# A change to a kernel

A Trainium2 kernel in raw Bass. Each change is traced through the code before it is run; then its result is given, and at the end why.

## The inputs

From the reference program:

~~~python
kernel_name = 'mk_seq_preln_d1_jaxref_r8_30298d'
_drawn_inputs = setup_inputs
def setup_inputs(seed: int=0):
    np.random.seed(seed)
    _w = jnp.asarray
    def _L0_attn_setup():
        import jax, jax.numpy as jnp
        import numpy as np
        D_MODEL = 128
        N_HEADS = 16
        D_HEAD = D_MODEL // N_HEADS
        B, L = (2, 256)
        key = jax.random.key(seed)
        ks = jax.random.split(key, 9)
        s = 1.0 / np.sqrt(D_MODEL)
        inp = {'x': jax.random.normal(ks[0], (B, L, D_MODEL), dtype=jnp.float32)}
        for i, name in enumerate(['wq', 'wk', 'wv', 'wo']):
            inp[name + '_w'] = jax.random.normal(ks[1 + 2 * i], (D_MODEL, D_MODEL), dtype=jnp.float32) * s
            inp[name + '_b'] = jax.random.normal(ks[2 + 2 * i], (D_MODEL,), dtype=jnp.float32) * 0.01
        return inp
    _L0_attn_in = _L0_attn_setup()
    def _L0_ffn_setup():
        import jax, jax.numpy as jnp
        import numpy as np
        NUM_EXPERTS = 8
        TOP_K = 2
        key = jax.random.key(seed)
        ks = jax.random.split(key, 6)
        B, S, D, H, E = (4, 128, 128, 256, NUM_EXPERTS)
        x = jax.random.normal(ks[0], (B, S, D), dtype=jnp.float32)
        Wg = jax.random.normal(ks[1], (D, E), dtype=jnp.float32) * 0.02
        W1 = jax.random.normal(ks[2], (E, D, H), dtype=jnp.float32) * 0.02
        b1 = jax.random.normal(ks[3], (E, H), dtype=jnp.float32) * 0.02
        W2 = jax.random.normal(ks[4], (E, H, D), dtype=jnp.float32) * 0.02
        b2 = jax.random.normal(ks[5], (E, D), dtype=jnp.float32) * 0.02
        return {'x': x, 'Wg': Wg, 'W1': W1, 'b1': b1, 'W2': W2, 'b2': b2}
    _L0_ffn_in = _L0_ffn_setup()
    _d = {'L0_attn_x': _L0_attn_in['x'], 'L0_attn_wq_w': _L0_attn_in['wq_w'], 'L0_attn_wq_b': _L0_attn_in['wq_b'], 'L0_attn_wk_w': _L0_attn_in['wk_w'], 'L0_attn_wk_b': _L0_attn_in['wk_b'], 'L0_attn_wv_w': _L0_attn_in['wv_w'], 'L0_attn_wv_b': _L0_attn_in['wv_b'], 'L0_attn_wo_w': _L0_attn_in['wo_w'], 'L0_attn_wo_b': _L0_attn_in['wo_b'], 'L0_ffn_Wg': _L0_ffn_in['Wg'], 'L0_ffn_W1': _L0_ffn_in['W1'], 'L0_ffn_b1': _L0_ffn_in['b1'], 'L0_ffn_W2': _L0_ffn_in['W2'], 'L0_ffn_b2': _L0_ffn_in['b2']}
    _x0 = _d['L0_attn_x']
    _d['L0_attn_x'] = jax.random.normal(jax.random.fold_in(jax.random.key(seed), 1), (8, 512, 128), dtype=_x0.dtype)
    del _x0
    return _d
def setup_inputs(seed=0):
    import zlib
    import numpy as np
    out = dict(_drawn_inputs(seed))
    spreads = {}
    factors = {'L0_attn_wq_b': 5.877,
     'L0_attn_wk_b': 8.0,
     'L0_attn_wv_b': 8.0,
     'L0_attn_wo_b': 200.0,
     'L0_ffn_Wg': 21.42,
     'L0_ffn_W1': 24.238,
     'L0_ffn_b1': 178.831,
     'L0_ffn_W2': 8.0,
     'L0_ffn_b2': 200.0}
    for name, (base, spread) in spreads.items():
        noise = np.random.default_rng([zlib.crc32(name.encode()), seed]).standard_normal(out[name].shape)
        drawn = base * np.exp(spread * noise) if base else spread * noise
        out[name] = jnp.asarray(drawn.astype(out[name].dtype))
    for name, factor in factors.items():
        out[name] = (out[name] * factor).astype(out[name].dtype)
    return out
~~~

## The kernel

This version passes the check below. Parts that the changes do not touch are left out, as marked.

~~~python
from contextlib import ExitStack
import concourse.bass as bass
from concourse import mybir
ALU = mybir.AluOpType
ACT = mybir.ActivationFunctionType
AX_X = mybir.AxisListType.X
F32 = mybir.dt.float32
BF16 = mybir.dt.bfloat16
I32 = mybir.dt.int32
U32 = mybir.dt.uint32
P = 128
HEADS = 16
DH = P // HEADS
EPS = 1e-5
def wait(eng, sem, value, most=None):
    if isinstance(value, int):
        value = value if most is None else min(value, most)
        if value <= 0:
            return
    eng.wait_ge(sem, value)
# ... lines 21 to 26 left out
def preln_linear_attention_moe(nc, x, w_qkv, b_qkvo, w_o, w_gate, w1, b1, w2, b2, out):
    B, L, D = x.shape
    E, _, H = w1.shape
    T = L // P
    N = B * T
    TOKENS = N * P
# ... lines 33 to 54 stand in the diff
    AHEAD = [range(0, T), range(T, 3 * T), range(3 * T, N)]
    assert D == P and T == 4 and H == HC * P
    with ExitStack() as ctx:
        def sb(name, shape, dt=F32):
            return ctx.enter_context(nc.sbuf_tensor(name, shape, dt))
# ... lines 60 to 76 stand in the diff
        bias_high = sb("bias_high", [P, 4 * D], BF16)
# ... lines 78 to 89 left out
        x_sb = sb("x_sb", [P, N * D])
# ... lines 91 to 97 left out
        back = sb("back", [P, N * K * D])
# ... lines 99 to 111 left out
        rows = sb("rows", [P, N, K, ROW])
# ... lines 113 to 118 left out
        top = sb("top", [P, T, E])
        top_i = sb("top_i", [P, T, E], U32)
        pick = sb("pick", [P, T, K, E])
# ... lines 122 to 147 stand in the diff
        hT = sb("hT", [P, W, HC, P])
        y_sb = sb("y_sb", [P, G, D])
        ps = ctx.enter_context(nc.psum_tensor("ps", [P, 8, 512], F32))
# ... lines 151 to 155 left out
        ps_T1 = ps[:, 6, 0:P]
        ps_qT = ps[:, 6, P:2 * P]
        ps_oT = ps[:, 6, 2 * P:3 * P]
# ... lines 159 to 166 stand in the diff
        ps_lg_last = ps[:, 1, 2 * D:2 * D + T * E].rearrange("p (t e) -> p t e", t=T)
# ... lines 168 to 175 stand in the diff
        eps_done, first_done = sem("eps_done"), sem("first_done")
        stats_raw, stats_done, log1_done, rstd_done, norm_done = sem("stats_raw"), sem("stats_done"), sem("log1_done"), sem("rstd_done"), sem("norm_done")
        xn_done, T1_done, xnT_done = sem("xn_done"), sem("T1_done"), sem("xnT_done")
        qkv_mm, qkv_done, qT_mm, qT_done = sem("qkv_mm"), sem("qkv_done"), sem("qT_mm"), sem("qT_done")
        outer_pool, outer_dve, run_done, kv_done, state_done = sem("outer_pool"), sem("outer_dve"), sem("run_done"), sem("kv_done"), sem("state_done")
        prod_done, o_done, oT_mm, oT_done = sem("prod_done"), sem("o_done"), sem("oT_mm"), sem("oT_done")
# ... lines 182 to 186 left out
        rows_done, T2_done, xn2T_done, lg_mm = sem("rows_done"), sem("T2_done"), sem("xn2T_done"), sem("lg_mm")
        gmax_done, shift_done, exp_done, gsum_done = sem("gmax_done"), sem("shift_done"), sem("exp_done"), sem("gsum_done")
        expert_done, grec_done, top_done, topi_done = sem("expert_done"), sem("grec_done"), sem("top_done"), sem("topi_done")
# ... lines 190 to 202 stand in the diff
        def tile(g):
# ... lines 204 to 213 stand in the diff
            return ap.rearrange("p (h a) -> p h a", h=HEADS)
        def bcast(ap):
# ... lines 216 to 224 stand in the diff
        def read(engine, numbers, most):
            return nc.values_load_multi_w_load_instructions(
                numbers, engines=[engine], min_val=0, max_val=most,
                skip_runtime_bounds_check_because="the table's steps bound them")[1]
        def block_step(stages, k):
            for lag, stage in stages:
                if 0 <= k - lag < BLOCKS:
# ... lines 232 to 239 stand in the diff
                return sp.dma_start(x_sb[:, b * T * D:(b + 1) * T * D].rearrange("p (t d) -> p t d", t=T), x_t[b])
            load_x(0).then_inc(x_in[0], 16)
            sp.dma_start(wqkv_sb[:, :], w_qkv).then_inc(w_qkv_in, 16)
# ... lines 243 to 247 left out
            sp.dma_start(w1_sb[:, :].rearrange("d (e h) -> d e h", e=E), w1.rearrange("e d h -> d e h")).then_inc(w_ffn, 16)
            sp.dma_start(b1_col[:, :], b1).then_inc(w_ffn, 16)
            for c in range(HC):
# ... lines 251 to 286 stand in the diff
            pool.wait_ge(fills, 1)
            pool.affine_select(out=ident[:, :], in_=ident[:, :], compare_op=ALU.not_equal, fill=1.0,
                               base=0, pattern=[[-1, P]], channel_multiplier=1).then_inc(ident_done, 1)
            pool.wait_ge(fills, N_FILLS)
            pool.affine_select(out=causal[:, :], in_=causal[:, :], compare_op=ALU.is_ge, fill=0.0,
                               base=0, pattern=[[1, P]], channel_multiplier=-1).then_inc(masks_done, 1)
            hm = heads(headmask[:, :])
            pool.affine_select(out=hm, in_=hm, compare_op=ALU.is_ge, fill=0.0,
                               base=0, pattern=[[-DH, HEADS], [0, DH]], channel_multiplier=1).then_inc(masks_done, 1)
            pool.affine_select(out=earlier[:, :], in_=earlier[:, :], compare_op=ALU.is_ge, fill=0.0,
                               base=-1, pattern=[[1, P]], channel_multiplier=-1).then_inc(consts, 1)
            pool.wait_ge(masks_done, 2)
            pool.affine_select(out=hm, in_=hm, compare_op=ALU.is_ge, fill=0.0,
# ... lines 300 to 311 stand in the diff
                wait(pool, qkv_done, g + 1)
                wait(pool, run_done, g + 1 - OUTER_RING)
                k = heads(qkv[:, g % QKV_RING, D:2 * D]).unsqueeze(2).to_broadcast([P, HEADS, DH, DH])
                v = heads(qkv[:, g % QKV_RING, 2 * D:3 * D]).unsqueeze(3).to_broadcast([P, HEADS, DH, DH])
# ... lines 316 to 327 stand in the diff
                wait(pool, chosen_done, g + 1)
# ... lines 329 to 333 left out
            def b2_split(g):
# ... lines 335 to 344 left out
                elif g == 9:
# ... lines 346 to 349 left out
                    pool.tensor_copy(b2_parts[32:33, :], b2_middle[32:33, :]).then_inc(b2_done, 1)
# ... lines 351 to 371 stand in the diff
            for part in range(3):
                act.dma_start(bias_bc[32 * part:32 * part + 1, :], b_qkvo.rearrange("(one n) -> one n", one=1)).then_inc(bias_in, 16)
# ... lines 374 to 399 left out
            def shift2_out(g):
                wait(act, rstd2_done, g + 1)
                act.activation(norm2[:, g, 1:2], mean2[:, g:g + 1], ACT.Identity, scale=norm2[:, g, 0:1]).then_inc(norm2_done, 1)
            def chosen(g):
# ... lines 404 to 413 stand in the diff
                wait(act, T1_done, g + 1 - RING)
                act.activation(xn[:, g % RING, :], tile(g), ACT.Identity, bias=norm[:, g, 1:2],
# ... lines 416 to 458 left out
            def xn2T_out(g):
                wait(act, T2_done, g + 1)
                wait(act, lg_mm, g + 1 - RING)
# ... lines 462 to 468 stand in the diff
            def xT_out(n):
# ... lines 470 to 521 left out
            xn2T_out(N - 2)
# ... lines 523 to 534 stand in the diff
            dve.memset(eps[:, :], EPS).then_inc(eps_done, 1)
            dve.memset(ident[:, :], 0.0).then_inc(fills, 1)
# ... lines 537 to 543 stand in the diff
            dve.memset(picked[:, 0, T, :], 0.0).then_inc(before_done, 1)
# ... lines 545 to 613 left out
            def softmax_end(g):
                if g % T < T - 1:
                    return
                b = g // T
                wait(dve, exp_done, b + 1)
                wait(dve, chosen_done, T * b)
                for u in range(T):
                    dve.max(top[:, u, :], expd[:, u, :]).then_inc(top_done, 1)
                dve.tensor_reduce(gsum[:, :], expd[:, :, :], AX_X, ALU.add).then_inc(gsum_done, 1)
                for u in range(T):
                    wait(dve, top_done, T * b + u + 1)
                    apart(dve)
                    dve.max_index(top_i[:, u, :], top[:, u, :], expd[:, u, :]).then_inc(topi_done, 1)
                wait(dve, topi_done, g + 1)
                wait(dve, expert_done, 1)
                if g + STATE_AFTER < N - 2:
                    wait(dve, kv_done, states(g + STATE_AFTER))
                numbers_e = ps_expert if g + STATE_AFTER < N - 2 else expert_no[:, :]
                dve.tensor_tensor(pick[:, :, :, :], top_i[:, :, 0:K].unsqueeze(3).to_broadcast([P, T, K, E]),
                                  numbers_e.unsqueeze(1).unsqueeze(1).to_broadcast([P, T, K, E]),
                                  ALU.is_equal).then_inc(pick_done, 1)
                wait(dve, gsum_done, b + 1)
                dve.reciprocal(grec[:, :], gsum[:, :]).then_inc(grec_done, 1)
                wait(dve, pick_done, b + 1)
                with nc.allow_low_precision("zero or one is exact in bfloat16"):
                    dve.tensor_reduce(picked[:, b, 0:T, :], pick[:, :, :, :].rearrange("p t k e -> p t e k"),
                                      AX_X, ALU.add).then_inc(picked_done, 1)
# ... lines 641 to 647 stand in the diff
                    return
# ... lines 649 to 669 left out
            mean1_out(2)
# ... lines 671 to 677 stand in the diff
                nonlocal steps
# ... lines 679 to 752 stand in the diff
            def w1_out(n):
                if n == 0:
                    dve.wait_ge(w_ffn, (2 + HC) * 16)
                wait(dve, h_mm, n + 1 - W)
# ... lines 757 to 764 stand in the diff
            for s in range(-2, N):
# ... lines 766 to 775 stand in the diff
# ... lines 776 to 779 left out
# ... lines 780 to 800 stand in the diff
# ... lines 801 to 873 left out
            def rank(g):
                if g % T < T - 1:
# ... lines 876 to 882 stand in the diff
                wait(pe, placeof_done, b)
                pe.matmul(ps_place, earlier[:, :], picked[:, b, 0:T, :], start=True, stop=False, skip_group_check=True)
                for u in range(T - 1):
# ... lines 886 to 894 stand in the diff
                    pe.matmul(ps[:, 2, 0:P], ident[:, :], ident[:, :], start=True, stop=True)
            pe.wait_ge(ident_done, 1)
            unread(9)
# ... lines 898 to 910 stand in the diff
# ... lines 911 to 989 left out
# ... lines 990 to 1001 stand in the diff
# ... lines 1002 to 1011 left out
            rank(N - T - 1)
# ... lines 1013 to 1022 stand in the diff
# ... lines 1023 to 1044 left out
~~~

## The check

Each version is built for the chip and then run in the instruction-level simulator with its race detector on. The run must end, and the outputs must be finite and agree with the reference within bounds. A version can fail by a data race, a semaphore race, a deadlock, NaN or inf, wrong values, a read of memory that it has not written, or a refusal by the build. The simulator fills memory that was never written with NaN and refuses most reads of bytes that still belong to an earlier tile. The race detector takes semaphore waits and drains, with what follows from them, as order. Queue order serves between TensorE's matmuls and transposes, except in the row-tile case below; on another engine it does not order a compute instruction's write after an earlier compute instruction's read, whatever the distance. It also counts as data races, when nothing orders them, two engines on one PSUM bank and 32-partition quadrant, reads included; two matmuls from different row tiles of one tiling mode into one bank and quadrant; and two Pool instructions in which different Q7 cores both read or both write the same 16 partitions, the cores being counted from each operand's start partition. A wait on an engine's compute instruction covers its earlier compute instructions. Most reads of SBUF or PSUM bytes last written under another tensor's name are refused, padding included.

## Change 1, to the kernel above

~~~diff
--- before.py
+++ after.py
@@ -33,22 +33,22 @@
     HC = H // P
     OUTER = D * DH
     K = 2
-    ROW = D + 2
-    REGION = TOKENS + P
+    ROW = D + 1
+    EARLY = 5
+    OFFSET = EARLY * L + 2 * P
+    REGION = TOKENS + 4 * P
     PAD_BLOCK = E * REGION
-    NOWHERE = K * TOKENS
     G = 16
     W = 4
     READ = 8
     STATE_AFTER = 7
-    BLOCKS = (K * TOKENS + E * (P - 1)) // P
-    EARLY = 5
-    FIRST = (K * EARLY * L - E * (P - 1)) // P
-    FIRST -= FIRST % READ
-    REST = BLOCKS - FIRST
-    GROUPS = (B - 2, B - 1, B)
-    QE = len(GROUPS) * E
-    CLOSING = [(b * T, T) for b in range(B - 1)] + [((B - 1) * T + u, T // 2) for u in range(0, T, T // 2)]
+    FIRST = (K * EARLY * L + E * (P - 1)) // P + 1
+    REST = (K * (B - EARLY) * L + E * (P - 1)) // P
+    BLOCKS = FIRST + REST
+    SIZE = (FIRST, REST)
+    QE = (EARLY * E, (B - EARLY) * E)
+    BEHIND = 10
+    CLOSING = [(b * T, T) for b in range(B - 1)] + [((B - 1) * T, T // 2), (N - 2, 1), (N - 1, 1)]
     RING = 4
     OUTER_RING = 4
     QKV_RING = 3 * T
@@ -60,17 +60,19 @@
         def sem(name):
             return ctx.enter_context(nc.semaphore(name))
         dispatched = nc.dram_tensor("dispatched", [PAD_BLOCK + P, ROW], F32, kind="Internal").ap()
-        returned = nc.dram_tensor("returned", [K * TOKENS, D], F32, kind="Internal").ap()
+        results = nc.dram_tensor("results", [PAD_BLOCK + P, D], F32, kind="Internal").ap()
         ident = sb("ident", [P, P])
         causal = sb("causal", [P, P])
         earlier = sb("earlier", [P, P], BF16)
         ones = sb("ones", [P, P], BF16)
         headmask = sb("headmask", [P, P])
         expert_no = sb("expert_no", [P, E])
-        region_of = sb("region_of", [1, QE])
-        region_h = sb("region_h", [P, E], BF16)
-        block_no = sb("block_no", [1, BLOCKS])
-        block_row = sb("block_row", [1, BLOCKS])
+        region_of = [sb(f"region_of{i}", [P, m]) for i, m in enumerate(QE)]
+        region_h = sb("region_h", [P, 2, E], BF16)
+        block_no = sb("block_no", [P, 1])
+        block_row = sb("block_row", [P, 1])
+        expert_step = sb("expert_step", [P, QE[0]])
+        one_row = sb("one_row", [P, QE[0]])
         padding = sb("padding", [P, ROW])
         wqkv_sb = sb("wqkv_sb", [P, 3 * D])
         bias_bc = sb("bias_bc", [P, 4 * D])
@@ -122,26 +124,22 @@
         picked = sb("picked", [P, B + 1, T + 1, E], BF16)
         place_of = sb("place_of", [P, T, K, E])
         slot = sb("slot", [P, N * K], I32)
-        cnt_i = sb("cnt_i", [1, QE], I32)
-        expert_step = sb("expert_step", [1, QE])
-        end_row = sb("end_row", [1, E], I32)
-        one_row = sb("one_row", [1, QE])
-        n_full = sb("n_full", [1, E])
-        end_full = sb("end_full", [1, E])
-        end_first = sb("end_first", [1, E + 1])
-        taken = sb("taken", [1, QE + E])
-        n_rest = sb("n_rest", [1, QE])
-        end_rest = sb("end_rest", [1, QE])
-        start_row = sb("start_row", [1, QE + 1])
-        jump = [sb(f"jump{i}", [1, m]) for i, m in enumerate((E, QE))]
-        past = [sb("past0", [1, FIRST, E])[:, :, :], bias_bc[0:1, 0:REST * QE // 2].bitcast(BF16).rearrange("p (m e) -> p m e", m=REST)]
-        skipped = [sb("skipped0", [1, FIRST, E])[:, :, :], sb("skipped1", [1, REST, QE])[:, :, :]]
-        row_f = [sb(f"row_f{i}", [1, m]) for i, m in enumerate((FIRST, REST))]
-        expert_f = [sb(f"expert_f{i}", [1, m]) for i, m in enumerate((FIRST, REST))]
-        row_at = [sb(f"row_at{i}", [1, m], I32) for i, m in enumerate((FIRST, REST))]
-        w1_at = [sb(f"w1_at{i}", [1, m], I32) for i, m in enumerate((FIRST, REST))]
-        b1_at = [sb(f"b1_at{i}", [1, m], I32) for i, m in enumerate((FIRST, REST))]
-        w2_at = [sb(f"w2_at{i}", [1, m], I32) for i, m in enumerate((FIRST, REST))]
+        end_row = sb("end_row", [1, 2, E], I32)
+        cnt_i = [sb(f"cnt_i{i}", [P, m], I32) for i, m in enumerate(QE)]
+        taken = [sb(f"taken{i}", [P, E + m]) for i, m in enumerate(QE)]
+        n_of = [sb(f"n_of{i}", [P, m]) for i, m in enumerate(QE)]
+        end_of = [sb(f"end_of{i}", [P, m]) for i, m in enumerate(QE)]
+        start_row = [sb(f"start_row{i}", [P, m + 1]) for i, m in enumerate(QE)]
+        jump = [sb(f"jump{i}", [P, m]) for i, m in enumerate(QE)]
+        steps_past = [sb(f"steps_past{i}", [P, m]) for i, m in enumerate(QE)]
+        rows_past = [sb(f"rows_past{i}", [P, m]) for i, m in enumerate(QE)]
+        expert_f = [sb(f"expert_f{i}", [P, 1]) for i in range(2)]
+        row_sum = [sb(f"row_sum{i}", [P, 1]) for i in range(2)]
+        row_f = [sb(f"row_f{i}", [P, 1]) for i in range(2)]
+        row_at = [sb(f"row_at{i}", [1, m], I32) for i, m in enumerate(SIZE)]
+        w1_at = [sb(f"w1_at{i}", [1, m], I32) for i, m in enumerate(SIZE)]
+        b1_at = [sb(f"b1_at{i}", [1, m], I32) for i, m in enumerate(SIZE)]
+        w2_at = [sb(f"w2_at{i}", [1, m], I32) for i, m in enumerate(SIZE)]
         xt = sb("xt", [P, G, ROW])
         xT = sb("xT", [P, W, P])
         w1_of = sb("w1_of", [P, W, H])
@@ -159,8 +157,8 @@
         ps_T2 = ps[:, 6, 3 * P:4 * P]
         ps_att = ps[:, 7, 0:P]
         ps_place = ps[:, 7, P:P + T * E].rearrange("p (t e) -> p t e", t=T)
-        ps_cnt = ps[0:1, 1, D + E:D + 2 * E]
-        ps_cnts = ps[0:1, 1, D + E:D + E + QE]
+        ps_cnt = [ps[:, 1, D + E:D + E + m] for m in QE]
+        ps_table = [ps[0:1, 6 + i, 0:2 * m].rearrange("p (two m) -> p two m", two=2) for i, m in enumerate(SIZE)]
         ps_qT_last = [ps[:, 0, 0:P], ps[:, 0, P:2 * P]]
         ps_att_last = [ps[:, 7, 0:P], ps[:, 5, 0:P], ps[:, 4, 0:P], ps[:, 5, 0:P]]
         ps_T2_last = [ps[:, 2, 0:P], ps[:, 3, 0:P]]
@@ -168,8 +166,8 @@
         ps_x = [ps[:, 2, 0:P], ps[:, 0, 0:P]]
         ps_h = [ps[:, 3 + u, 0:H] for u in range(2)]
         ps_y = [ps[:, 5 + u, 0:D] for u in range(2)]
-        passed, fills, ident_done, masks_done, ids_done, consts = (
-            sem("passed"), sem("fills"), sem("ident_done"), sem("masks_done"), sem("ids_done"), sem("consts"))
+        passed, fills, ident_done, masks_done, consts = (
+            sem("passed"), sem("fills"), sem("ident_done"), sem("masks_done"), sem("consts"))
         x_in = [sem(f"x_in{b}") for b in range(B)]
         w_qkv_in, w_o_in, w_g_in, w_ffn = sem("w_qkv_in"), sem("w_o_in"), sem("w_g_in"), sem("w_ffn")
         bias_in, bias_step, bias_done = sem("bias_in"), sem("bias_step"), sem("bias_done")
@@ -190,13 +188,14 @@
         chosen_done, pick_done, picked_done, before_done, place_mm = (
             sem("chosen_done"), sem("pick_done"), sem("picked_done"), sem("before_done"), sem("place_mm"))
         placeof_done, slot_done, dispatch_first, dispatch_rest = sem("placeof_done"), sem("slot_done"), sem("dispatch_first"), sem("dispatch_rest")
+        found_done, table_mm = sem("found_done"), sem("table_mm")
         cnt_mm, cnt_read, table_step, end_row_done, pads_done = sem("cnt_mm"), sem("cnt_read"), sem("table_step"), sem("end_row_done"), sem("pads_done")
         table_done = [sem("first_table_done"), sem("rest_table_done")]
         b2_in, b2_step, b2_done = sem("b2_in"), sem("b2_step"), sem("b2_done")
         xt_in = [sem(f"xt_in{t}") for t in range(G)]
         TX_done, xT_done, w1_done, h_mm, hT_done, y_mm, y_done = (
             sem("TX_done"), sem("xT_done"), sem("w1_done"), sem("h_mm"), sem("hT_done"), sem("y_mm"), sem("y_done"))
-        return_done = [sem(f"return_done{t}") for t in range(G)]
+        results_in = [sem(f"results_in{b}") for b in range(B)]
         back_in = [sem(f"back_in{u}") for u in range(len(CLOSING))]
         first_added, both_added = sem("first_added"), sem("both_added")
         stored = sem("stored")
@@ -204,10 +203,13 @@
             return x_sb[:, g * P:(g + 1) * P]
         def states(g):
             return (T - 1) * (g // T) + g % T if g >= 0 else 0
-        def returns(t, n):
-            return (n - t - 1) // G + 1 if n > t else 0
         def blocks_until(b):
-            return min((K * (b + 1) * L + E * (P - 1)) // P, BLOCKS)
+            first = b < EARLY
+            return (0 if first else FIRST) + (K * (b + 1 - (0 if first else EARLY)) * L + E * (P - 1)) // P
+        def batch_of(n):
+            return next(b for b in range(B) if b == B - 1 or n < blocks_until(b))
+        def blocks_of(b):
+            return sum(1 for n in range(BLOCKS) if batch_of(n) == b)
         def batches(g):
             return (g + 1) // T if g >= 0 else 0
         def heads(ap):
@@ -216,9 +218,9 @@
             return ap.partition_broadcast(P)
         x_t = x.rearrange("b (t p) d -> b p t d", p=P)
         out_t = out.rearrange("b (t p) d -> b p t d", p=P)
-        back_t = returned.rearrange("(b t p k) d -> b p t (k d)", b=B, t=T, k=K)
         N_FILLS = 6
-        N_CONSTS = 8
+        ADDED_AT = (48, 58, 68, 78)
+        N_CONSTS = 14
         block = ctx.enter_context(nc.Block())
         def apart(eng):
             eng.sem_inc(passed, 1)
@@ -232,8 +234,9 @@
                     stage(k - lag)
         def numbers(table, n):
             part, at = (0, n) if n < FIRST else (1, n - FIRST)
-            last = min(at + READ, (FIRST, REST)[part])
-            return part, table[part][0:1, at:last]
+            return part, table[part][0:1, at:min(at + READ, SIZE[part])]
+        def reads(n):
+            return (n if n < FIRST else n - FIRST) % READ == 0
         @block.sync
         def _(sp):
             def load_x(b):
@@ -251,36 +254,41 @@
                 sp.dma_start(w2_sb[:, c, :].rearrange("p (e d) -> p e d", e=E),
                              w2[:, c * P:(c + 1) * P, :].rearrange("e p d -> p e d")).then_inc(w_ffn, 16)
             sp.dma_start(b2_bc[:, :], bcast(b2)).then_inc(b2_in, 16)
-            sp.wait_ge(consts, N_CONSTS)
             sp.wait_ge(fills, N_FILLS)
             sp.dma_start(dispatched[PAD_BLOCK:PAD_BLOCK + P, :], padding[:, :]).then_inc(pads_done, 16)
             row_of = {}
+            result_row = {}
+            def pad_ends(i):
+                sp.wait_ge(end_row_done, i + 1)
+                for row in read(mybir.EngineType.SP, end_row[0:1, i, 0:E], PAD_BLOCK):
+                    sp.dma_start(dispatched[bass.ds(row, P), :], padding[:, :]).then_inc(pads_done, 16)
             def load_block(n):
-                if n == FIRST:
-                    sp.wait_ge(end_row_done, 1)
-                    for row in read(mybir.EngineType.SP, end_row[0:1, 0:E], PAD_BLOCK):
-                        sp.dma_start(dispatched[bass.ds(row, P), :], padding[:, :]).then_inc(pads_done, 16)
-                if n % READ == 0:
+                if n == FIRST - 12:
+                    pad_ends(1)
+                if reads(n):
                     part, at = numbers(row_at, n)
                     sp.wait_ge(table_done[part], 4)
                     row_of.update(enumerate(read(mybir.EngineType.SP, at, PAD_BLOCK), n))
                 if n == 0:
+                    sp.wait_ge(pads_done, 16 * (E + 1))
                     sp.wait_ge(dispatch_first, 16 * K * T * EARLY)
                 if n == FIRST:
-                    sp.wait_ge(pads_done, 16 * (E + 1))
+                    sp.wait_ge(pads_done, 16 * (2 * E + 1))
                     sp.wait_ge(dispatch_rest, 16 * K * (N - T * EARLY))
-                wait(sp, return_done[n % G], 16 * (n // G))
+                wait(sp, y_done, n + 1 - G)
                 sp.dma_start(xt[:, n % G, :], dispatched[bass.ds(row_of[n], P), :]).then_inc(xt_in[n % G], 16)
-            for n in range(BLOCKS):
-                load_block(n)
-            for u, (g, tiles) in enumerate(CLOSING):
-                b = g // T
-                if b + 1 in GROUPS or b == 0:
-                    if g % T == 0:
-                        for t in range(G):
-                            sp.wait_ge(return_done[t], 16 * returns(t, blocks_until(max(b, GROUPS[0] - 1))))
-                sp.dma_start(back[:, g * K * D:(g + tiles) * K * D].rearrange("p (t f) -> p t f", t=tiles),
-                             back_t[b][:, g % T:g % T + tiles, :]).then_inc(back_in[u], 16)
+            def store_block(n):
+                if reads(n):
+                    part, at = numbers(row_at, n)
+                    result_row.update(enumerate(read(mybir.EngineType.SP, at, PAD_BLOCK), n))
+                sp.wait_ge(y_done, n + 1)
+                sp.dma_start(results[bass.ds(result_row[n], P), :], y_sb[:, n % G, :]).then_inc(results_in[batch_of(n)], 16)
+            pad_ends(0)
+            for n in range(BLOCKS + BEHIND):
+                if n < BLOCKS:
+                    load_block(n)
+                if n >= BEHIND:
+                    store_block(n - BEHIND)
             sp.wait_ge(stored, 16 * len(CLOSING))
         @block.gpsimd
         def _(pool):
@@ -300,12 +308,11 @@
                                base=DH - 1, pattern=[[DH, HEADS], [0, DH]], channel_multiplier=-1).then_inc(masks_done, 1)
             pool.iota(expert_no[:, :], pattern=[[1, E]], base=0, channel_multiplier=0,
                       allow_small_or_imprecise_dtypes=True).then_inc(consts, 1)
-            pool.iota(region_of[:, :], pattern=[[0, len(GROUPS)], [REGION, E]], base=0, channel_multiplier=0,
+            for i in range(2):
+                pool.iota(region_of[i][:, :], pattern=[[0, QE[i] // E], [REGION, E]], base=i * OFFSET, channel_multiplier=0,
+                          allow_small_or_imprecise_dtypes=True).then_inc(consts, 1)
+            pool.iota(region_h[0:1, :, :], pattern=[[OFFSET, 2], [REGION, E]], base=0, channel_multiplier=0,
                       allow_small_or_imprecise_dtypes=True).then_inc(consts, 1)
-            pool.iota(region_h[0:1, :], pattern=[[REGION, E]], base=0, channel_multiplier=0,
-                      allow_small_or_imprecise_dtypes=True).then_inc(consts, 1)
-            pool.iota(rows[:, :, :, D:ROW].bitcast(I32), pattern=[[P * K, N], [1, K], [0, ROW - D]], base=0,
-                      channel_multiplier=K).then_inc(ids_done, 1)
             def outer_product(g):
                 if g % 2:
                     return
@@ -316,12 +323,17 @@
                 pool.tensor_tensor(outer[:, g % OUTER_RING, :].rearrange("p (h b a) -> p h b a", h=HEADS, b=DH), k, v,
                                    ALU.mult).then_inc(outer_pool, 1)
                 if g == 0:
-                    pool.iota(padding[:, D:ROW].bitcast(I32), pattern=[[0, ROW - D]], base=NOWHERE, channel_multiplier=0).then_inc(consts, 1)
-                    pool.iota(block_no[:, :], pattern=[[1, BLOCKS]], base=0, channel_multiplier=0,
+                    pool.iota(block_no[:, :], pattern=[[0, 1]], base=0, channel_multiplier=1,
                               allow_small_or_imprecise_dtypes=True).then_inc(consts, 1)
-                    pool.iota(block_row[:, :], pattern=[[P, BLOCKS]], base=0, channel_multiplier=0,
+                    pool.iota(block_row[:, :], pattern=[[0, 1]], base=0, channel_multiplier=P,
                               allow_small_or_imprecise_dtypes=True).then_inc(consts, 1)
                     pool.memset(one_row[:, :], 1.0).then_inc(consts, 1)
+                    pool.memset(expert_step[:, :], 1.0).then_inc(consts, 1)
+                    pool.wait_ge(consts, 9)
+                    pool.memset(expert_step[:, :].rearrange("p (q e) -> p q e", e=E)[:, :, E - 1], float(1 - E)).then_inc(consts, 1)
+                    for i in range(2):
+                        pool.memset(taken[i][:, 0:E], 0.0).then_inc(consts, 1)
+                        pool.memset(start_row[i][:, QE[i]:QE[i] + 1], float(PAD_BLOCK)).then_inc(consts, 1)
             def dispatch(g):
                 wait(pool, slot_done, batches(g - g % T + T - 1))
                 wait(pool, rows_done, g + 1)
@@ -351,21 +363,23 @@
                     pool.wait_ge(b2_done, 2)
                     pool.tensor_tensor(b2_parts[64:65, :], b2_bc[64:65, :], b2_middle[64:65, :], ALU.subtract).then_inc(b2_done, 1)
                     pool.wait_ge(b2_done, 3)
-            def send_back(n):
-                wait(pool, y_done, n + 1)
+            def gather(g):
+                if g % T == 0:
+                    pool.wait_ge(results_in[g // T], 16 * blocks_of(g // T))
+                unit = next(u for u, (first, tiles) in enumerate(CLOSING) if first <= g < first + tiles)
                 apart(pool)
-                pool.indirect_dma_start(
-                    out=returned[:, :], out_offset=bass.IndirectOffsetOnAxis(ap=xt[:, n % G, D:D + 1].bitcast(I32), axis=0),
-                    in_=y_sb[:, n % G, :], in_offset=None,
-                    bounds_check=K * TOKENS - 1, oob_is_err=False).then_inc(return_done[n % G], 16)
+                for k in range(K):
+                    pool.indirect_dma_start(
+                        out=back[:, (g * K + k) * D:(g * K + k + 1) * D], out_offset=None, in_=results[:, :],
+                        in_offset=bass.IndirectOffsetOnAxis(ap=slot[:, g * K + k:g * K + k + 1], axis=0)).then_inc(back_in[unit], 16)
             for s in range(N + 16):
                 if s >= 16:
                     dispatch(s - 16)
                 if s < N:
                     outer_product(s)
                     b2_split(s)
-            for n in range(BLOCKS):
-                send_back(n)
+            for g in range(N):
+                gather(g)
         @block.scalar
         def _(act):
             act.wait_ge(bias_step, 1)
@@ -404,10 +418,9 @@
                 if g % T < T - 1:
                     return
                 b = g // T
-                wait(act, ids_done, 1)
                 wait(act, grec_done, b + 1)
                 for u in range(T):
-                    act.activation(rows[:, g + 1 - T + u, :, D + 1], top[:, u, 0:K], ACT.Identity,
+                    act.activation(rows[:, g + 1 - T + u, :, D], top[:, u, 0:K], ACT.Identity,
                                    scale=grec[:, u:u + 1]).then_inc(chosen_done, 1)
             def normalize(g):
                 wait(act, norm_done, 1 + (g >= AHEAD[1].start) + (g >= AHEAD[2].start))
@@ -462,7 +475,7 @@
                 act.activation(xn2T[:, g % RING, :], ps_T2 if g < N - 7 else ps_T2_last[g % 2], ACT.Identity).then_inc(xn2T_done, 1)
             bias_at = {}
             def bias_registers(n):
-                if n % READ == 0:
+                if reads(n):
                     part, at = numbers(b1_at, n)
                     act.wait_ge(table_done[part], 3)
                     bias_at.update(enumerate(read(mybir.EngineType.Activation, at, (E - 1) * HC), n))
@@ -523,12 +536,17 @@
             xn2T_out(N - 1)
             exponentials(N - 1)
             chosen(N - 1)
-            for k in range(-3, BLOCKS + 3):
-                block_step(block_stages, k)
-            for u, (g, tiles) in enumerate(CLOSING):
+            def store(u):
+                g, tiles = CLOSING[u]
                 act.wait_ge(both_added, u + 1)
                 act.dma_start(out_t[g // T][:, g % T:g % T + tiles, :],
                               x_sb[:, g * D:(g + tiles) * D].rearrange("p (t d) -> p t d", t=tiles)).then_inc(stored, 16)
+            for k in range(-3, BLOCKS + 3):
+                block_step(block_stages, k)
+                if k in ADDED_AT:
+                    store(ADDED_AT.index(k) - 1) if ADDED_AT.index(k) else None
+            for u in range(len(ADDED_AT) - 1, len(CLOSING)):
+                store(u)
         @block.vector
         def _(dve):
             dve.memset(bias_bc[:, :], 0.0).then_inc(bias_step, 1)
@@ -537,7 +555,7 @@
             dve.memset(causal[:, :], 1.0).then_inc(fills, 1)
             dve.memset(headmask[:, :], 1.0).then_inc(fills, 1)
             dve.memset(earlier[:, :], 1.0).then_inc(fills, 1)
-            dve.memset(region_h[:, :], 0.0).then_inc(fills, 1)
+            dve.memset(region_h[:, :, :], 0.0).then_inc(fills, 1)
             dve.memset(padding[:, :], 0.0).then_inc(fills, 1)
             dve.memset(ones[:, :], 1.0).then_inc(bias_done, 1)
             dve.memset(bias_parts[:, :], 0.0).then_inc(bias_step, 1)
@@ -641,7 +659,7 @@
                 wait(dve, picked_done, b + 1)
                 wait(dve, before_done, b + 1)
                 with nc.allow_low_precision("whole numbers up to 64 are exact in bfloat16"):
-                    dve.tensor_reduce(picked[:, b + 1, T, :], picked[:, b, :, :].rearrange("p t e -> p e t"),
+                    dve.tensor_reduce(picked[:, b + 1, T, :], picked[:, b, 0:T + (b != EARLY), :].rearrange("p t e -> p e t"),
                                       AX_X, ALU.add).then_inc(before_done, 1)
             def places(g):
                 if g % T < T - 1:
@@ -671,7 +689,7 @@
             scale1_out(1)
             mean1_out(3)
             dve.wait_ge(masks_done, 3)
-            dve.wait_ge(consts, 4)
+            dve.wait_ge(consts, 5)
             dve.tensor_copy(ps_expert, expert_no[:, :]).then_inc(expert_done, 1)
             steps = 0
             def step(ins):
@@ -679,74 +697,64 @@
                 steps += 1
                 ins.then_inc(table_step, 1)
                 dve.wait_ge(table_step, steps)
-            def experts_of(i):
-                dve.tensor_scalar(w1_at[i][:, :], expert_f[i][:, :], float(E - 1), float(H), ALU.min, ALU.mult).then_inc(table_done[i], 1)
-                dve.tensor_scalar(b1_at[i][:, :], expert_f[i][:, :], float(E - 1), float(HC), ALU.min, ALU.mult).then_inc(table_done[i], 1)
-                dve.tensor_scalar(w2_at[i][:, :], expert_f[i][:, :], float(E - 1), float(D), ALU.min, ALU.mult).then_inc(table_done[i], 1)
-            def count_first():
-                dve.wait_ge(cnt_mm, 1)
-                dve.tensor_copy(cnt_i[:, 0:E], ps_cnt).then_inc(cnt_read, 1)
-            def first_table():
+            def counts(i):
+                dve.wait_ge(cnt_mm, i + 1)
                 dve.wait_ge(consts, N_CONSTS)
-                dve.wait_ge(cnt_read, 1)
-                step(dve.tensor_scalar(cnt_i[:, 0:E], cnt_i[:, 0:E], P.bit_length() - 1, None, ALU.arith_shift_right))
-                step(dve.tensor_copy(n_full[:, :], cnt_i[:, 0:E]))
-                step(dve.tensor_tensor_scan(end_full[:, :], one_row[:, 0:E], n_full[:, :], 0.0, ALU.mult, ALU.add))
-                step(dve.tensor_scalar(jump[0][:, :], n_full[:, :], -float(P), float(REGION), ALU.mult, ALU.add))
-                step(dve.tensor_tensor(past[0], block_no[:, 0:FIRST].unsqueeze(2).to_broadcast([1, FIRST, E]),
-                                       end_full[:, :].unsqueeze(1).to_broadcast([1, FIRST, E]), ALU.is_ge))
-                step(dve.tensor_reduce(expert_f[0][:, :], past[0], AX_X, ALU.add))
-                experts_of(0)
-                step(dve.tensor_tensor(skipped[0], past[0], jump[0][:, :].unsqueeze(1).to_broadcast([1, FIRST, E]), ALU.mult))
-                step(dve.tensor_reduce(row_f[0][:, :], skipped[0], AX_X, ALU.add))
-                step(dve.tensor_tensor(row_f[0][:, :], row_f[0][:, :], block_row[:, 0:FIRST], ALU.add))
-                dve.tensor_scalar(row_at[0][:, :], row_f[0][:, :], float(PAD_BLOCK), None, ALU.min).then_inc(table_done[0], 1)
-            def left_by_first():
-                step(dve.memset(end_first[:, 0:1], 0.0))
-                step(dve.tensor_scalar(end_first[:, 1:E + 1], end_full[:, :], float(FIRST), None, ALU.min))
-                step(dve.tensor_tensor(taken[:, 0:E], end_first[:, 1:E + 1], end_first[:, 0:E], ALU.subtract))
-                step(dve.memset(expert_step[:, :], 1.0))
-                for q in range(1, len(GROUPS)):
-                    step(dve.memset(expert_step[:, q * E - 1:q * E], float(1 - E)))
-                step(dve.memset(start_row[:, QE:QE + 1], float(PAD_BLOCK)))
-            def rest_ends():
-                dve.wait_ge(cnt_mm, 2)
-                dve.tensor_tensor(end_row[:, :], ps_cnts[:, QE - E:QE], region_of[0:1, 0:E], ALU.add).then_inc(end_row_done, 1)
-                step(dve.tensor_scalar(cnt_i[:, :], ps_cnts, float(P - 1), None, ALU.add))
-                step(dve.tensor_scalar(cnt_i[:, :], cnt_i[:, :], P.bit_length() - 1, None, ALU.arith_shift_right))
-                step(dve.tensor_copy(taken[:, E:QE + E], cnt_i[:, :]))
-                step(dve.tensor_tensor(n_rest[:, :], taken[:, E:QE + E], taken[:, 0:QE], ALU.subtract))
-                step(dve.tensor_tensor_scan(end_rest[:, :], one_row[:, :], n_rest[:, :], 0.0, ALU.mult, ALU.add))
+                dve.tensor_tensor(end_row[:, i, :], ps_cnt[i][0:1, QE[i] - E:QE[i]], region_of[i][0:1, 0:E], ALU.add).then_inc(end_row_done, 1)
+                dve.tensor_scalar(cnt_i[i][:, :], ps_cnt[i], float(P - 1), None, ALU.add).then_inc(cnt_read, 1)
+            def blocks_of_groups(i):
+                dve.wait_ge(cnt_read, i + 1)
+                step(dve.tensor_scalar(cnt_i[i][:, :], cnt_i[i][:, :], P.bit_length() - 1, None, ALU.arith_shift_right))
+                step(dve.tensor_copy(taken[i][:, E:E + QE[i]], cnt_i[i][:, :]))
+            def ends(i):
+                step(dve.tensor_tensor(n_of[i][:, :], taken[i][:, E:E + QE[i]], taken[i][:, 0:QE[i]], ALU.subtract))
+                step(dve.tensor_tensor_scan(end_of[i][:, :], one_row[:, 0:QE[i]], n_of[i][:, :], 0.0, ALU.mult, ALU.add))
+            def jumps(i):
+                step(dve.scalar_tensor_tensor(out=start_row[i][:, 0:QE[i]], in0=taken[i][:, 0:QE[i]], scalar=float(P), in1=region_of[i][:, :],
+                                              op0=ALU.mult, op1=ALU.add))
+                step(dve.tensor_tensor(jump[i][:, :], start_row[i][:, 1:QE[i] + 1], start_row[i][:, 0:QE[i]], ALU.subtract))
+                step(dve.scalar_tensor_tensor(out=jump[i][:, :], in0=n_of[i][:, :], scalar=-float(P), in1=jump[i][:, :],
+                                              op0=ALU.mult, op1=ALU.add))
+            def experts_found(i):
+                step(dve.scalar_tensor_tensor(out=steps_past[i][:, :], in0=end_of[i][:, :], scalar=block_no[:, 0:1], in1=expert_step[:, 0:QE[i]],
+                                              op0=ALU.is_le, op1=ALU.mult))
+                dve.tensor_reduce(expert_f[i][:, :], steps_past[i][:, :], AX_X, ALU.add).then_inc(found_done, 1)
+            def rows_found(i):
+                step(dve.scalar_tensor_tensor(out=rows_past[i][:, :], in0=end_of[i][:, :], scalar=block_no[:, 0:1], in1=jump[i][:, :],
+                                              op0=ALU.is_le, op1=ALU.mult))
+                step(dve.tensor_reduce(row_sum[i][:, :], rows_past[i][:, :], AX_X, ALU.add))
+                dve.scalar_tensor_tensor(out=row_f[i][:, :], in0=row_sum[i][:, :], scalar=start_row[i][:, 0:1], in1=block_row[:, :],
+                                         op0=ALU.add, op1=ALU.add).then_inc(found_done, 1)
+            def table(i):
+                dve.wait_ge(table_mm, i + 1)
+                dve.tensor_scalar(w1_at[i][:, :], ps_table[i][:, 0, :], float(E - 1), float(H), ALU.min, ALU.mult).then_inc(table_done[i], 1)
+                dve.tensor_scalar(b1_at[i][:, :], ps_table[i][:, 0, :], float(E - 1), float(HC), ALU.min, ALU.mult).then_inc(table_done[i], 1)
+                dve.tensor_scalar(w2_at[i][:, :], ps_table[i][:, 0, :], float(E - 1), float(D), ALU.min, ALU.mult).then_inc(table_done[i], 1)
+                dve.tensor_scalar(row_at[i][:, :], ps_table[i][:, 1, :], float(PAD_BLOCK), None, ALU.min).then_inc(table_done[i], 1)
+            def first_found():
+                blocks_of_groups(0)
+                ends(0)
+                jumps(0)
+                experts_found(0)
+                rows_found(0)
             def rest_table(k):
                 if k == 3:
-                    rest_ends()
+                    counts(1)
+                elif k == 4:
+                    blocks_of_groups(1)
                 elif k == 5:
-                    with nc.allow_low_precision("zero or one is exact in bfloat16"):
-                        step(dve.tensor_tensor(past[1], block_no[:, 0:REST].unsqueeze(2).to_broadcast([1, REST, QE]),
-                                               end_rest[:, :].unsqueeze(1).to_broadcast([1, REST, QE]), ALU.is_ge))
+                    ends(1)
+                elif k == 6:
+                    jumps(1)
                 elif k == 7:
-                    step(dve.tensor_tensor(skipped[1], past[1], expert_step[:, :].unsqueeze(1).to_broadcast([1, REST, QE]), ALU.mult))
-                elif k == 9:
-                    step(dve.tensor_reduce(expert_f[1][:, :], skipped[1], AX_X, ALU.add))
-                elif k == 10:
-                    experts_of(1)
-                elif k == 11:
-                    step(dve.scalar_tensor_tensor(out=start_row[:, 0:QE], in0=taken[:, 0:QE], scalar=float(P), in1=region_of[:, :],
-                                                  op0=ALU.mult, op1=ALU.add))
-                    step(dve.tensor_tensor(jump[1][:, :], start_row[:, 1:QE + 1], start_row[:, 0:QE], ALU.subtract))
-                    step(dve.scalar_tensor_tensor(out=jump[1][:, :], in0=n_rest[:, :], scalar=-float(P), in1=jump[1][:, :],
-                                                  op0=ALU.mult, op1=ALU.add))
-                elif k == 13:
-                    step(dve.tensor_tensor(skipped[1], past[1], jump[1][:, :].unsqueeze(1).to_broadcast([1, REST, QE]), ALU.mult))
-                elif k == 15:
-                    step(dve.tensor_reduce(row_f[1][:, :], skipped[1], AX_X, ALU.add))
-                elif k == 17:
-                    step(dve.scalar_tensor_tensor(out=row_f[1][:, :], in0=row_f[1][:, :], scalar=start_row[:, 0:1],
-                                                  in1=block_row[:, 0:REST], op0=ALU.add, op1=ALU.add))
-                    dve.tensor_scalar(row_at[1][:, :], row_f[1][:, :], float(PAD_BLOCK), None, ALU.min).then_inc(table_done[1], 1)
+                    experts_found(1)
+                elif k == 8:
+                    rows_found(1)
+                elif k == 14:
+                    table(1)
             w1_from = {}
             def registers(n):
-                if n % READ == 0:
+                if reads(n):
                     part, at = numbers(w1_at, n)
                     dve.wait_ge(table_done[part], 3)
                     w1_from.update(enumerate(read(mybir.EngineType.DVE, at, (E - 1) * H), n))
@@ -757,8 +765,9 @@
                 dve.tensor_copy(w1_of[:, n % W, :], w1_sb[:, bass.ds(w1_from[n], H)]).then_inc(w1_done, 1)
             def y_weighted(n):
                 wait(dve, y_mm, n + 1)
-                wait(dve, return_done[n % G], 16 * (n // G))
-                dve.tensor_scalar(y_sb[:, n % G, :], ps_y[n % 2], xt[:, n % G, D + 1:D + 2], None, ALU.mult).then_inc(y_done, 1)
+                if n >= G:
+                    dve.wait_ge(results_in[batch_of(n - G)], 16 * blocks_of(batch_of(n - G)))
+                dve.tensor_scalar(y_sb[:, n % G, :], ps_y[n % 2], xt[:, n % G, D:D + 1], None, ALU.mult).then_inc(y_done, 1)
             block_stages = [(5, y_weighted), (0, w1_out), (-3, registers)]
             tile_stages = [(5, add_residual), (9, softmax_end), (1, attend_sum), (8, softmax_start), (0, attend), (0, scales_ahead),
                            (9, places), (2, state_out), (-2, outer_product), (-2, statistics_ahead)]
@@ -766,10 +775,10 @@
                 for lag, stage in tile_stages:
                     if 0 <= s - lag < N:
                         stage(s - lag)
-            softmax_end(N - 2 * T - 1)
-            count_first()
+            counts(0)
             state_out(N - 2)
             add_residual(N - 5)
+            softmax_end(N - 2 * T - 1)
             attend_sum(N - 1)
             state_out(N - 1)
             places(N - 2 * T - 1)
@@ -780,21 +789,26 @@
             softmax_start(N - T - 1)
             softmax_end(N - T - 1)
             places(N - T - 1)
-            first_table()
-            left_by_first()
+            first_found()
             softmax_start(N - 1)
             softmax_end(N - 1)
+            table(0)
             places(N - 1)
+            def closing(u):
+                g, tiles = CLOSING[u]
+                x2_u = x_sb[:, g * D:(g + tiles) * D].rearrange("p (t d) -> p t d", t=tiles)
+                y_u = back[:, g * K * D:(g + tiles) * K * D].rearrange("p (t k d) -> p t k d", t=tiles, k=K)
+                dve.wait_ge(back_in[u], 16 * K * tiles)
+                dve.tensor_tensor(x2_u, x2_u, y_u[:, :, 0, :], ALU.add).then_inc(first_added, 1)
+                dve.wait_ge(first_added, u + 1)
+                dve.tensor_tensor(x2_u, x2_u, y_u[:, :, 1, :], ALU.add).then_inc(both_added, 1)
             for k in range(-3, BLOCKS + 5):
                 block_step(block_stages, k)
                 rest_table(k)
-            for u, (g, tiles) in enumerate(CLOSING):
-                x2_u = x_sb[:, g * D:(g + tiles) * D].rearrange("p (t d) -> p t d", t=tiles)
-                y_u = back[:, g * K * D:(g + tiles) * K * D].rearrange("p (t k d) -> p t k d", t=tiles, k=K)
-                dve.wait_ge(back_in[u], 16)
-                dve.tensor_tensor(x2_u, x2_u, y_u[:, :, 0, :], ALU.add).then_inc(first_added, 1)
-                dve.wait_ge(first_added, u + 1)
-                dve.tensor_tensor(x2_u, x2_u, y_u[:, :, 1, :], ALU.add).then_inc(both_added, 1)
+                if k in ADDED_AT:
+                    closing(ADDED_AT.index(k))
+            for u in range(len(ADDED_AT), len(CLOSING)):
+                closing(u)
         @block.tensor
         def _(pe):
             def transpose1(g):
@@ -876,7 +890,7 @@
                     return
                 b = g // T
                 if b == 0:
-                    pe.wait_ge(consts, 4)
+                    pe.wait_ge(consts, 5)
                 wait(pe, picked_done, b + 1)
                 wait(pe, before_done, b + 1)
                 wait(pe, x2_done, g + 5, N - T + 1)
@@ -886,9 +900,10 @@
                     pe.matmul(ps_place[:, u + 1:T, :], ones[:, :],
                               picked[:, b, u, :].unsqueeze(1).to_broadcast([P, T - 1 - u, E]),
                               start=False, stop=False, skip_group_check=True)
-                pe.matmul(ps_place, ones[:, :], picked[:, b, T, :].unsqueeze(1).to_broadcast([P, T, E]),
-                          start=False, stop=False, skip_group_check=True)
-                pe.matmul(ps_place, ones[:, :], region_h[:, :].unsqueeze(1).to_broadcast([P, T, E]),
+                if b != EARLY:
+                    pe.matmul(ps_place, ones[:, :], picked[:, b, T, :].unsqueeze(1).to_broadcast([P, T, E]),
+                              start=False, stop=False, skip_group_check=True)
+                pe.matmul(ps_place, ones[:, :], region_h[:, b // EARLY, :].unsqueeze(1).to_broadcast([P, T, E]),
                           start=False, stop=True, skip_group_check=True).then_inc(place_mm, 1)
             def unread(n):
                 for _ in range(n):
@@ -898,13 +913,20 @@
             def count_first():
                 pe.wait_ge(before_done, EARLY + 1)
                 pe.wait_ge(state_done, states(N - 3) - 1)
-                pe.matmul(ps_cnt, ones[:, 0:1], picked[:, EARLY, T, :], start=True, stop=True).then_inc(cnt_mm, 1)
+                pe.matmul(ps_cnt[0], ones[:, :], picked[:, 1:EARLY + 1, T, :], start=True, stop=True).then_inc(cnt_mm, 1)
             def count_groups():
                 pe.wait_ge(before_done, B + 1)
-                pe.matmul(ps_cnts, ones[:, 0:1], picked[:, GROUPS[0]:B + 1, T, :], start=True, stop=True).then_inc(cnt_mm, 1)
+                pe.matmul(ps_cnt[1], ones[:, :], picked[:, EARLY + 1:B + 1, T, :], start=True, stop=True).then_inc(cnt_mm, 1)
+            def in_a_row(i):
+                if i == 0:
+                    pe.wait_ge(oT_done, N)
+                pe.wait_ge(found_done, 2 * i + 1)
+                pe.matmul(ps_table[i][:, 0, :], expert_f[i][:, :], ident[:, 0:SIZE[i]], start=True, stop=True)
+                pe.wait_ge(found_done, 2 * i + 2)
+                pe.matmul(ps_table[i][:, 1, :], row_f[i][:, :], ident[:, 0:SIZE[i]], start=True, stop=True).then_inc(table_mm, 1)
             w2_from = {}
             def registers(n):
-                if n % READ == 0:
+                if reads(n):
                     part, at = numbers(w2_at, n)
                     pe.wait_ge(table_done[part], 3)
                     w2_from.update(enumerate(read(mybir.EngineType.PE, at, (E - 1) * D), n))
@@ -990,12 +1012,12 @@
             last_state(N - 2)
             last_project_out(N - 4)
             last_o_transposed(N - 3)
-            rank(N - 2 * T - 1)
             last_state(N - 1)
             last_project_out(N - 3)
             last_transpose2(N - 7)
             last_gate(N - 8)
             last_o_transposed(N - 2)
+            rank(N - 2 * T - 1)
             last_project_out(N - 2)
             last_transpose2(N - 6)
             last_o_transposed(N - 1)
@@ -1013,10 +1035,13 @@
             last_transpose2(N - 1)
             last_gate(N - 2)
             last_gate(N - 1)
+            in_a_row(0)
             rank(N - 1)
             count_groups()
             for k in range(-3, BLOCKS + 4):
                 block_step(block_stages, k)
+                if k == 12:
+                    in_a_row(1)
 _OUT = (8, 512, 128)
 def kernel(L0_attn_x, L0_attn_wq_w, L0_attn_wq_b, L0_attn_wk_w, L0_attn_wk_b, L0_attn_wv_w, L0_attn_wv_b,
            L0_attn_wo_w, L0_attn_wo_b, L0_ffn_Wg, L0_ffn_W1, L0_ffn_b1, L0_ffn_W2, L0_ffn_b2):
~~~

### Trace

1. Hunks, with B=8, L=512, T=4, N=32, E=8, K=2.
- Constants: ROW=129, OFFSET=2816, REGION=4608, PAD_BLOCK=36864, FIRST=6136//128+1=48, REST=4088//128=31, BLOCKS=79, QE=(40,24), 10 CLOSING units.
- `returned` becomes `results` [36992,128]; the table buffers become per-part and 128 partitions wide.
- `ps_cnt` spans all partitions of bank 1; `ps_table` is partition 0 of banks 6 and 7.
- Semaphores: `ids_done` and `return_done` go; `found_done`, `table_mm`, `results_in[b]` come.
- Helpers `blocks_until`, `batch_of`, `blocks_of`, `reads`; N_CONSTS=14.
- SP: `pad_ends`, `load_block`, new `store_block`.
- Pool: new constants; `gather` replaces `send_back`.
- ACT: weight in column D; early stores.
- DVE: counts restart at b=5, new table code, `y_weighted` wait, early `closing`.
- PE: `rank`, counts, `in_a_row`, `rank(23)` moved later.

2. Do the constant counts match? Pool increments `consts` for earlier, expert_no, region_of twice, region_h (5), block_no, block_row, one_row, expert_step (9), its patch (10), and four memsets (14). The waits 5, 9 and 14 agree. SP lost its `consts` wait. `padding` is now written only by the DVE memset, and `sp.wait_ge(fills, N_FILLS)` covers that. `region_h` holds 256·(18e+11) ≤ 256·137, which is exact in bf16.

3. Are the rows in range and written? Part 0 of expert e ends at most at 2560+128 < 2816. Part 1 ends at most at 2816+1536+128=4480 < 4608.
- `0:T + (b != EARLY)` makes picked[6,T] batch 5 alone, and `rank` skips picked[5,T] for b=5.
- `taken` is 0 followed by the ceiling of each cumulative count over 128. `n_of` is its difference per group.
- The last partial block reads rows covered by `pad_ends`. The waits are `pads_done` 144 at n=0 and 272 at n=48, and part 1's pads are issued at n=36, after the first wait.
No unwritten read arises here.

4. Batch bookkeeping. `blocks_until` = 15, 23, 31, 39, 47, 63, 71, 79, so `blocks_of` = 15, 8, 8, 8, 8, 16, 8, 8, with block 47 counted in batch 5. Tokens of batch b lie in blocks below the sum of ceilings, which `blocks_until(b)` bounds. `gather` waits for `results_in[b]` at its full count, batch after batch, so tokens lying in an earlier batch's blocks are covered too. `back_in[u]` gets K·tiles DMAs, and `16 * K * tiles` matches.

5. Can the store ring lock?
- y_weighted(16) needs stores 0..14. Store 14 follows load 24, which needs `y_done` 9.
- y_weighted(31) needs stores 15..22.
- The tightest case is y_weighted(63), which needs stores 47..62. Store 62 needs `y_done` 63, given by y_weighted(62), whose own wait is batch 4 (stores 39..46). Load 72, ahead of store 62, needs `y_done` 57.
- `pad_ends(1)` needs counts(1), which DVE runs at k=3.
- closing(0..3) at k=48, 58, 68, 78 need stores up to 14, 22, 30, 38. ACT's store(u) comes ten steps after closing(u).
No cycle forms. The same waits close slot reuse: `wait(sp, y_done, n + 1 - G)` for `xt`, and `results_in` for `y_sb`.

6. Does moving counts(0) ahead of softmax_end(23) lock? PE's `count_first` needs `before_done` 6, reached by softmax_end(19) at s=28. It also needs `state_done` 21, where states(29)=22 and state_out(29) runs at s=31. Its call site is left out. In the old code DVE's count preceded attend_sum(31), whose sum `last_o_transposed(N - 1)` takes by its name, and the call is not among the printed lines 990 to 1001. That places it earlier, ahead of the moved rank(23). rank(23) waits `x2_done` 28 and `picked_done` 6, which add_residual(27) and softmax_end(23) supply in that order.

7. PSUM banks.
- Bank 1: `count_groups` waits `before_done` 9, an increment DVE makes after counts(0). Some other bank 1 writers are left out.
- Bank 6: in_a_row(0) waits `oT_done` N, and some of the bank's other readers are left out. The second `start=True` clears bits, not data, so columns 0:48 stay readable. table(0) makes four reads, and PE waits only `table_done` 3. However, `ps_y[1]` (bank 6) is written for block 1, whose `xt` load follows `sp.wait_ge(table_done[part], 4)`, so the fourth read is covered through that chain.
- Bank 7: in_a_row(1) waits `found_done` 3, raised after places(31). The block stages use banks 0 and 2 to 6.
- Operands: lhsT [128,1] fp32 against `ident[:, 0:48]` gives [1,48]. Each new DVE op has at most one PSUM input, and its SBUF inputs start at partition 0.

8. What do idle blocks do? For a block number at or past the last `end_of`, the jumps add up to `start_row[QE]`=PAD_BLOCK plus a multiple of 128. `ALU.min` with `float(PAD_BLOCK)` then gives row 36864 for every such block.
- Loading it repeatedly is only reading.
- The old `send_back` dropped these rows through `NOWHERE` and `oob_is_err=False`.
- The new `store_block` writes them all: `sp.dma_start(results[bass.ds(result_row[n], P), :], y_sb[:, n % G, :])`.

How many are idle? Part 0 holds 5120 picks, so the sum of eight ceilings lies between 40 and 47, against 48 blocks. Block 47 is always idle. Block 46 is busy only if the padding totals 896 rows, an average of 112 of at most 127 per expert. About 64 per expert is typical, giving roughly 44 busy blocks and stores 44..47 all aimed at results[36864:36992].

9. Is anything between store 46 and store 47? SP runs load 57 (wait `y_done` 42), then `sp.wait_ge(y_done, 48)`. y_weighted(47) waited `results_in[batch_of(31)]`, which is batch 3, stores 31..38 only. Store 46 increments `results_in[4]`, which DVE first waits for at y_weighted(55). SP never waits on `results_in`. The Trainium skill, "DMA: Bandwidth & Descriptors", states that two DMAs on one engine or queue are not ordered, that a later descriptor may finish its write first, and that only the completion semaphore orders them. So two DRAM writes hit the same 128 rows with no order between them. The same repeats among the trailing idle blocks of part 1, where 24 to 31 of 31 are busy. The data are zero-weighted and never gathered, so the outputs would be unaffected.

10. Space. The large `skipped` and `past0` buffers go, the new ones take under 200 bytes a partition each, and `rows` and `xt` shrink. No overflow follows. SP holds up to three sets of eight register values, and the Trainium skill does not say whether that fits.

11. Weighing. The counts, ranges, banks and wait chains close on printed lines, except where call sites are left out. The one open fault is the unordered write-after-write on the pad block of `results`. It is present on every schedule once two consecutive blocks are idle, which these input sizes make nearly certain. It should be reported near store 45 to 47, as a data race in DRAM. A pass would need the detector to let these same-queue writes through.

Verdict before the run: it fails with a data race (chance of passing: 30 in 100).

### Result

The version failed with a data race.

~~~text
RaceCondition: Single-core race (core 0)
WRITE(results) without proper synchronization with prior op WRITE(results) that updates results_in4 to 96, but this WRITE only waited on results_in4 >= 0. Both are SDMA packets (numbered per (queue, engine) ring, over the whole run, in the order their producers registered them): prior is packets on HWDGE queue of SP (qSPDynamicHW) engines 0,1,2,3,4,5,6,7,8,9,10,11,12,13,14,15 (#132 on engine 0); current is packets on HWDGE queue of SP (qSPDynamicHW) engines 0,1,2,3,4,5,6,7,8,9,10,11,12,13,14,15 (#134 on engine 0): same ring (engine 0), but no packet from #132 up to (not including) #134 carries [cut]
Prior Instruction I-1001 :  SP DMACopy out=[dt.float32@results_set:R[SP_tmp_999][[128, 128], [1, 128]], R64[SP_bcreg1_lo:SP_bcreg1_hi]] in=[dt.float32@y_sb_set+1536:[[2048, 128], [1, 128]], R64[SP_bcreg1_lo:SP_bcreg1_hi]] queue=qSPDynamicHW mode=Copy oob_is_err=True cce_op=AluOpType.bypass single_packet=False ant_dge_precooked=True  update:S[results_in4]+=16
Current Instruction I-1013 :  SP DMACopy out=[dt.float32@results_set:R[SP_tmp_1011][[128, 128], [1, 128]], R64[SP_bcreg1_lo:SP_bcreg1_hi]] in=[dt.float32@y_sb_set+1664:[[2048, 128], [1, 128]], R64[SP_bcreg1_lo:SP_bcreg1_hi]] queue=qSPDynamicHW mode=Copy oob_is_err=True cce_op=AluOpType.bypass single_packet=False ant_dge_precooked=True  update:S[results_in4]+=16
~~~

## Trying a fix

Steps 8 and 9 found it. I-1001 (#132) and I-1013 (#134) are stores of `y_sb` slots 12 and 13 (offsets 1536 and 1664) and both update `results_in4`, so they are blocks 44 and 45, idle and aimed at row `PAD_BLOCK`. The line's end is cut. Idle blocks need distinct rows.

~~~diff
--- before.py
+++ after.py
@@ -39,4 +39,5 @@
     REGION = TOKENS + 4 * P
     PAD_BLOCK = E * REGION
+    LAST_PAD = PAD_BLOCK + (E - 1) * P
     G = 16
     W = 4
@@ -60,6 +61,6 @@
         def sem(name):
             return ctx.enter_context(nc.semaphore(name))
-        dispatched = nc.dram_tensor("dispatched", [PAD_BLOCK + P, ROW], F32, kind="Internal").ap()
-        results = nc.dram_tensor("results", [PAD_BLOCK + P, D], F32, kind="Internal").ap()
+        dispatched = nc.dram_tensor("dispatched", [LAST_PAD + P, ROW], F32, kind="Internal").ap()
+        results = nc.dram_tensor("results", [LAST_PAD + P, D], F32, kind="Internal").ap()
         ident = sb("ident", [P, P])
         causal = sb("causal", [P, P])
@@ -256,5 +257,6 @@
             sp.dma_start(b2_bc[:, :], bcast(b2)).then_inc(b2_in, 16)
             sp.wait_ge(fills, N_FILLS)
-            sp.dma_start(dispatched[PAD_BLOCK:PAD_BLOCK + P, :], padding[:, :]).then_inc(pads_done, 16)
+            for pad in range(PAD_BLOCK, LAST_PAD + P, P):
+                sp.dma_start(dispatched[pad:pad + P, :], padding[:, :]).then_inc(pads_done, 16)
             row_of = {}
             result_row = {}
@@ -269,10 +271,10 @@
                     part, at = numbers(row_at, n)
                     sp.wait_ge(table_done[part], 4)
-                    row_of.update(enumerate(read(mybir.EngineType.SP, at, PAD_BLOCK), n))
+                    row_of.update(enumerate(read(mybir.EngineType.SP, at, LAST_PAD), n))
                 if n == 0:
-                    sp.wait_ge(pads_done, 16 * (E + 1))
+                    sp.wait_ge(pads_done, 16 * 2 * E)
                     sp.wait_ge(dispatch_first, 16 * K * T * EARLY)
                 if n == FIRST:
-                    sp.wait_ge(pads_done, 16 * (2 * E + 1))
+                    sp.wait_ge(pads_done, 16 * 3 * E)
                     sp.wait_ge(dispatch_rest, 16 * K * (N - T * EARLY))
                 wait(sp, y_done, n + 1 - G)
@@ -281,5 +283,5 @@
                 if reads(n):
                     part, at = numbers(row_at, n)
-                    result_row.update(enumerate(read(mybir.EngineType.SP, at, PAD_BLOCK), n))
+                    result_row.update(enumerate(read(mybir.EngineType.SP, at, LAST_PAD), n))
                 sp.wait_ge(y_done, n + 1)
                 sp.dma_start(results[bass.ds(result_row[n], P), :], y_sb[:, n % G, :]).then_inc(results_in[batch_of(n)], 16)
@@ -731,5 +733,5 @@
                 dve.tensor_scalar(b1_at[i][:, :], ps_table[i][:, 0, :], float(E - 1), float(HC), ALU.min, ALU.mult).then_inc(table_done[i], 1)
                 dve.tensor_scalar(w2_at[i][:, :], ps_table[i][:, 0, :], float(E - 1), float(D), ALU.min, ALU.mult).then_inc(table_done[i], 1)
-                dve.tensor_scalar(row_at[i][:, :], ps_table[i][:, 1, :], float(PAD_BLOCK), None, ALU.min).then_inc(table_done[i], 1)
+                dve.tensor_scalar(row_at[i][:, :], ps_table[i][:, 1, :], float(LAST_PAD), None, ALU.min).then_inc(table_done[i], 1)
             def first_found():
                 blocks_of_groups(0)
~~~

Unclamped, idle rows are `PAD_BLOCK` plus 128 times the distance from the last end: at most 8 distinct blocks in part 0 and 7 in part 1. Part 1's idle stores follow y_weighted(63), which waited for all of `results_in[5]`, and y_weighted(55), which waited for `results_in[4]`. Eight pad blocks are filled, and `pads_done` waits become 256 and 384. The remaining risk is a hidden fault, such as `gather` naming all of `results` beside later stores. Chance of passing: 76 in 100.

The patched version passed the check.

The pass confirms that idle blocks with rows of their own remove the overlap, and that `gather` over all of `results` beside later stores is accepted; the patched version was not run on a chip. The patch cures the fault and adds no order between stores. It costs seven more pad DMAs, which the first load awaits, and larger `dispatched` and `results`. Part 1's idle rows change through the same `table(i)`, so no other place needs mending.

## Why change 1 failed

Two DMA writes to the same bytes need a completion wait between them, even on one queue: the Trainium skill, "DMA: Bandwidth & Descriptors", states that only the completion semaphore orders them. Before the change, `send_back` dropped idle rows through `NOWHERE` and `oob_is_err=False`, so after its one fill the shared row was only read.

By the code only the checker objects: both stores carry zero-weighted data to rows `gather` never indexes (chip not run).

The trace in hindsight. Steps 8 and 9 decided it, and their estimate of stores 44..47 fits the reported pair.

One slip is in step 5: "ACT's store(u) comes ten steps after closing(u)" holds for u=0..2; store(3) follows ACT's block loop. Step 1's "128 partitions wide" is too broad: `end_row`, `row_at`, `w1_at`, `b1_at` and `w2_at` stay on one partition. Neither touches the cause.

Step 6 and step 7's banks 1 and 6 rested on left-out lines, and step 8's 44 busy blocks was an estimate. The first result settled step 10's register doubt, since the build passed, and step 11's doubt about same-queue writes. That run stopped at store 45, before the later gathers and closings of steps 4 and 5. The patched version ran through them and passed.

To carry over. When a table clamped to one dummy row is reused from load addresses as store addresses, count the entries that reach the clamp. Two DMA writes to that row need a completion wait between them or rows of their own, even on one queue.
